# Adaptive-LayerNorm block with linear attention and top-two mixture-of-experts feed-forward

A Trainium2 kernel in raw Bass, and a series of changes to it. Each change is traced through the code, then its result is given.

The kernel first runs eight superblocks of 512 tokens. Each is normalised, transposed and modulated on the tensor, scalar and vector engines, and the softmaxed keys and queries are summed into a context. It then walks four groups of 1024 tokens that form the attention output, pick two experts per token and write token rows to expert lists in DRAM. Last, each expert runs its listed rows in blocks of 256 through two matrix products, and the results are added into the output by indirect DMA. Every engine has its own instruction stream and the streams meet only in counted semaphores, some of them primed with `TWO`, `FOUR`, `ONE` or `CREDIT`. Within the vector stream, `link` attaches an increment of `s_dve` to an instruction and waits for it before the next one is issued.

## The inputs

The reference program's inputs, by name, type and shape:

~~~text
L0_attn_x: float32 [1, 4096, 256]
L0_attn_w_qkv: float32 [256, 3072]
L0_attn_w_out: float32 [1024, 256]
L0_attn_b_out: float32 [256]
L0_ffn_Wg: float32 [256, 8]
L0_ffn_bg: float32 [8]
L0_ffn_W1: float32 [8, 256, 1024]
L0_ffn_b1: float32 [8, 1024]
L0_ffn_W2: float32 [8, 1024, 256]
L0_ffn_b2: float32 [8, 256]
L0_c: float32 [1, 256]
L0_wmod: float32 [256, 1536]
~~~

## The kernel

This version passes the check below. Parts that the changes do not touch are left out, as marked.

~~~python
from contextlib import ExitStack
import concourse.bass as bass
from concourse import mybir
F32 = mybir.dt.float32
F32R = mybir.dt.float32r
BF16 = mybir.dt.bfloat16
I32 = mybir.dt.int32
ALU = mybir.AluOpType
ACT = mybir.ActivationFunctionType
AX = mybir.AxisListType.X
P = 128
N = 4096
D = 256
C = D // P
HD = 1024
J = HD // P
DH = 64
TILES = N // P
ST = 4
SBN = TILES // ST
STOK = ST * P
E = 8
FH = 1024
M = FH // P
GT = 8
GROUPS = TILES // GT
BT = 256
BI = BT // P
CAP = N + BT
ROW = D + E + 1
MAXB = N // BT
EPS = 1e-5
SCALE = DH ** -0.5
BIG = 3.0e38
def bc(ap, axis, shape):
    return ap.unsqueeze(axis).to_broadcast(shape)
class Link:
    def __init__(self, eng, sem):
        self.eng, self.sem, self.base, self.n = eng, sem, 0, 0
    def link(self, ins):
        self.n += 1
        ins.then_inc(self.sem, 1)
        self.eng.wait_ge(self.sem, self.base + self.n)
    def link_apart(self, ins, turn):
        self.link(ins)
        self.eng.sem_inc(turn, 1)
    def enter(self, reg):
        self.reg = reg
        self.eng.reg_mov(reg, self.base + self.n)
        self.begin()
    def begin(self):
        self.n = 0
        self.base = self.eng.snap(self.reg, min_val=0, max_val=60000)
    def end(self):
        self.eng.reg_add(self.reg, self.reg, self.n)
        self.n = 0
def adaln_block(nc, x, w_qkv, w_out, b_out, Wg, bg, W1, b1, W2, b2, cvec, wmod, out):
    ctx = ExitStack()
    with ctx:
        def sb(name, shape, dt, stack=ctx):
            return stack.enter_context(nc.sbuf_tensor(name, shape, dt))
        def sem(name):
            return ctx.enter_context(nc.semaphore(name))
        ps = ctx.enter_context(nc.psum_tensor("ps", [P, 8, 512], F32))
# ... lines 65 to 183 left out
        lists = nc.dram_tensor("lists", [E * CAP, ROW], F32).ap()
        h_store = nc.dram_tensor("h_store", [SBN, 2, P, C, STOK], F32).ap()
# ... lines 186 to 275 left out
        TWO = 2
        FOUR = 4
        ONE = 1
        DMA2 = 32
        LISTED = 16 * 2 * GT
        G_END = 2 * LISTED
        CREDIT = 16
        KT, TR, CX = 4, 6, 7
        AT, RT, LG, RK = 0, 2, 4, 6
# ... lines 285 to 287 left out
        def three(pairs):
            ops = [(a, b) for (ah, al), (bh, bl) in pairs for a, b in ((ah, bh), (ah, bl), (al, bh))]
            return [(a, b, i == 0, i == len(ops) - 1) for i, (a, b) in enumerate(ops)]
        def superblocks(eng, body):
            with eng.Fori(0, SBN - 2) as s:
                body(s, True, True)
            body(SBN - 2, True, False)
            body(SBN - 1, False, False)
        def experts(eng, reg, body):
            def one(e, par, last):
                nb = eng.value_load(blocks[0:1, bass.ds(e, 1)], min_val=1, max_val=MAXB)
                body(e, par, nb, last)
            with eng.Fori(0, E // 2 - 1) as ep:
                one(ep * 2, 0, False)
                one(ep * 2 + 1, 1, False)
            one(E - 2, 0, False)
            one(E - 1, 1, True)
        def block_counter(eng, name):
            reg = eng.alloc_register(name)
            eng.reg_mov(reg, 0)
            return reg
        def now(eng, reg):
            return eng.snap(reg, min_val=0, max_val=N // BT * 2 + E)
        block = ctx.enter_context(nc.Block())
        @block.sync
        def _(sp):
            def wait_reg(s, value):
                sp.wait_ge(s, value)
                sp.sem_inc(s_turn, 1)
            for s in s_x1out:
                sp.sem_inc(s, CREDIT)
            sp.dma_start(c_rows[:, :], cvec.rearrange("a (c p) -> (a c) p", p=P)).then_inc(s_c, 16)
            sp.dma_start(b1_rows[:, :], b1.rearrange("e (m p) -> (e m) p", p=P)).then_inc(s_c, 16)
# ... lines 321 to 323 left out
            sp.dma_start(bo_bc[:, :], b_out.partition_broadcast(P)).then_inc(s_small, 16)
            sp.dma_start(bg_bc[:, :], bg.partition_broadcast(P)).then_inc(s_small, 16)
            sp.dma_start(wg_raw[:, :, :], Wg.rearrange("(c p) e -> p c e", p=P)).then_inc(s_small, 16)
            sp.dma_start(wv_raw[:, :, :], w_qkv[:, 2 * HD:3 * HD].rearrange("(c p) n -> p c n", p=P)).then_inc(s_fold_in, 16)
            sp.dma_start(wout_sb[:, :, :], w_out.rearrange("(j p) n -> p j n", p=P)).then_inc(s_fold_in, 16)
            def spread(s, load_next, reuse):
                if load_next:
                    wait_reg(s_xn, s + 1)
                    sp.dma_start(x_in[:, :, :], x_t[:, bass.ds((s + 1) * ST, ST), :]).then_inc(s_x, 16)
                if reuse:
                    wait_reg(s_kt, (s - 1) * J)
                wait_reg(s_hlo, (s + 1) * C)
                if s is 0 or s is 1:
                    par = s
                else:
                    par = s & 1
                sp.dma_start(h_k[:, bass.ds(par, 1), :, :, :].rearrange("p a b c t -> p (a b c t)").bitcast(F32),
                             h_q[:, :, :, :].rearrange("p b c t -> p (b c t)").bitcast(F32)).then_inc(s_hk, 16)
                sp.dma_start(h_store[bass.ds(s, 1), :, :, :, :].rearrange("a b p c t -> p (a b) (c t)"),
                             h_q[:, :, :, :].rearrange("p b c t -> p b (c t)").bitcast(F32)).then_inc(s_hst, 16)
            spread(0, True, False)
            spread(1, True, False)
            with sp.Fori(2, SBN - 1) as s:
                spread(s, True, True)
            spread(SBN - 1, False, True)
            sp.wait_ge(s_ctx, SBN * J + TWO)
            sp.wait_ge(s_acc, SBN * J + TWO)
            sp.wait_ge(s_qlo, TILES)
            sp.wait_ge(s_al, SBN * J)
            sp.wait_ge(s_hk, 16 * SBN)
            sp.wait_ge(s_hst, 16 * SBN)
            def load_group(g):
                par = g % 2
                if g >= 2:
                    sp.wait_ge(s_row, (g - 1) * GT)
                    sp.wait_ge(s_at, (g - 1) * GT)
                for part in range(2):
                    for u in range(2):
                        sp.dma_start(h_b[:, par, part, u, :, :].rearrange("p c t -> p (c t)").bitcast(F32),
                                     h_store[2 * g + u, part, :, :, :].rearrange("p c t -> p (c t)")).then_inc(s_hb[par], 16)
                sp.dma_start(x_b[:, par, :, :], x_t[:, g * GT:(g + 1) * GT, :]).then_inc(s_xb[par], 16)
# ... lines 365 to 370 left out
            for g in range(GROUPS):
                if 1 <= g < GROUPS - 1:
                    load_group(g + 1)
                for half in range(2):
                    sp.wait_ge(s_x1, g * GT + half * 4 + 4 + TWO)
                    t0 = g * GT + half * 4
                    sp.dma_start(out_t[:, t0:t0 + 4, :], x1[:, half * 4:half * 4 + 4, :]).then_inc(s_x1out[half], 16)
            sp.wait_ge(s_counts, 1)
            with sp.Fori(0, E) as e:
# ... lines 380 to 385 left out
            def load_rows(e, b):
                gv = now(sp, g)
                wait_reg(s_meta, gv + ONE)
                wait_reg(s_bt, gv + ONE)
                sp.dma_start(listed[:, :, :], lists[bass.ds(e * CAP + b * BT, BT), :].rearrange("(p i) c -> p i c", i=BI)).then_inc(s_rows, 16)
                sp.reg_add(g, g, 1)
            def expert(e, par, nb, last):
                if not last:
                    wait_reg(s_wlo, e + 1)
                    sp.dma_start(w1_raw[:, :, :], W1[bass.ds(e + 1, 1), :, :].rearrange("a (c p) n -> p (a c) n", p=P)).then_inc(s_wraw, 16)
                    sp.dma_start(w2_raw[:, :, :], W2[bass.ds(e + 1, 1), :, :].rearrange("a (m p) n -> p (a m) n", p=P)).then_inc(s_wraw, 16)
                with sp.Fori(0, nb) as b:
                    load_rows(e, b)
# ... lines 399 to 404 left out
        def _(pool):
# ... lines 406 to 424 left out
            pool.wait_ge(s_whqk, 1)
            pool.tensor_tensor(wqk_lo[:, :, 0:HD], wqk_raw[:, :, 0:HD], wqk_hi[:, :, 0:HD].bitcast(F32), ALU.subtract).then_inc(s_wlqk, 1)
            with pool.Fori(0, SBN) as s:
                for i in range(ST):
# ... lines 429 to 433 left out
                    pool.tensor_tensor(qh[:, :, 1, :], q_exp[:, i % 2, :].rearrange("p (j d) -> p j d", d=P),
                                       qh[:, :, 0, :].bitcast(F32), ALU.subtract).then_inc(s_qlo, 1)
            with pool.Fori(0, GROUPS // 2) as gg:
                for par in range(2):
                    pool.wait_ge(s_spot, gg * 2 + (par + 1 + TWO))
                    pool.sem_inc(s_turn_pool, 1)
                    for i in range(GT):
                        for k in range(2):
                            pool.indirect_dma_start(lists[:, :], bass.IndirectOffsetOnAxis(ap=spot_i[:, par, i, k:k + 1], axis=0),
                                                    rows[:, par, i, :], None).then_inc(s_list[par], 16)
                    if par == 1:
                        for q in range(2):
# ... lines 446 to 453 left out
            def expert(e, par, nb, last):
                if not last:
                    pool.wait_ge(s_whi, e * 2 + 3)
                    pool.tensor_tensor(w1_lo[1 - par][:, :, :], w1_raw[:, :, :], w1_hi[1 - par][:, :, :].bitcast(F32), ALU.subtract).then_inc(s_pool, 1)
                    pool.wait_ge(s_whi, e * 2 + 4)
                    pool.tensor_tensor(w2_lo[1 - par][:, :, :], w2_raw[:, :, :], w2_hi[1 - par][:, :, :].bitcast(F32), ALU.subtract).then_inc(s_wlo, 1)
                with pool.Fori(0, nb) as b:
                    gv = now(pool, g)
                    for i in range(BI):
                        pool.wait_ge(s_y, gv * 2 + (i + 1 + TWO))
                        pool.wait_ge(s_added, gv * 32 + (16 * i + DMA2))
                        pool.sem_inc(s_turn_pool, 1)
                        pool.indirect_dma_start(out[:, :], bass.IndirectOffsetOnAxis(ap=y_id[:, i:i + 1], axis=0),
                                                y[:, i, :], None, compute_op=ALU.add).then_inc(s_added, 16)
                    pool.reg_add(g, g, 1)
            experts(pool, g, expert)
# ... lines 470 to 472 left out
        def _(act):
# ... lines 474 to 476 left out
            def inverse_root(y, v, count):
                act.wait_ge(s_var, count)
                act.activation(y, v, ACT.Ln).then_inc(s_ln, 1)
                act.wait_ge(s_ln, count)
                act.activation(y, y, ACT.Exp, scale=-0.5).then_inc(s_rs, 1)
            def h_hi(s, c, buffers_used):
                act.wait_ge(s_xt, s * C + (c + 1))
                if buffers_used and c == 0:
                    act.wait_ge(s_q, s * ST)
                    act.wait_ge(s_hk, s * 16)
                    act.wait_ge(s_hst, s * 16)
                act.activation(h_q[:, 0, c, :], ps[:, c, :], ACT.Identity, bias=modc[:, 0, c:c + 1],
                               scale=modc[:, 1, c:c + 1]).then_inc(s_hhi, 1)
            def q_e(s, i):
                act.wait_ge(s_qs, s * ST + (i + 1))
                act.activation(q_exp[:, i % 2, :], q_exp[:, i % 2, :], ACT.Exp, scale=SCALE).then_inc(s_qe, 1)
            def q_hi(s, i):
                act.wait_ge(s_qn, s * ST + (i + 1))
                qh = q_hl[:, bass.ds(s & 1, 1), i, :, :, :].rearrange("p a j l d -> p (a j) l d")
                act.activation(qh[:, :, 0, :], q_exp[:, i % 2, :].rearrange("p (j d) -> p j d", d=P), ACT.Copy).then_inc(s_qhi, 1)
            inverse_root(ln_y[:, :], ln_v[:, :], 1)
            act.wait_ge(s_cTc, 1)
            act.activation(silu_t[:, :], silu_c[:, :], ACT.Exp, scale=-1.0).then_inc(s_silu_e, 1)
            act.wait_ge(s_modr, 1)
            for c in range(C):
                h_hi(0, c, False)
# ... lines 503 to 513 left out
            def body(s, more, more2):
                def k_e(j):
                    act.wait_ge(s_nm, s * J + (j + 1))
                    act.wait_ge(s_kT, s * J + (j - 1 + TWO))
                    act.activation(k_exp[:, j % 2, :], ps[:, KT + j % 2, :], ACT.Exp, bias=k_nmax[:, j:j + 1],
                                   accum_out=k_part[:, j:j + 1]).then_inc(s_ke, 1)
                    act.activation(k_alpha[:, j:j + 1], k_dm[:, j:j + 1], ACT.Exp).then_inc(s_al, 1)
                def k_h(j):
                    act.wait_ge(s_kT, s * J + (j + 1 + TWO))
                    act.wait_ge(s_ctx, s * J + (j - 1 + TWO))
                    act.activation(k_hi[:, j % 2, :, :].rearrange("p t e -> p (t e)"), ps[:, TR, :], ACT.Copy).then_inc(s_khi, 1)
# ... lines 525 to 548 left out
                    def root(i):
                        inverse_root(bn_y[:, i:i + 1], bn_v[:, i:i + 1], gg * 2 * GT + (par * GT + i + 1 + SBN))
# ... lines 551 to 561 left out
            def block_hi(n):
                act.wait_ge(s_bt, n + 1 + ONE)
                for c in range(C):
                    last = act.activation(xT_hi[:, c, :], ps[:, XTB, c * BT:(c + 1) * BT], ACT.Identity,
                                          bias=modc[:, 2, c:c + 1], scale=modc[:, 3, c:c + 1])
                last.then_inc(s_bhi, 1)
            block_hi(0)
            def expert(e, par, nb, last):
                with act.Fori(0, nb) as b:
                    gv = now(act, g)
                    for k in range(M // 2):
                        act.wait_ge(s_f1, gv * 4 + (k + 1))
                        act.wait_ge(s_hid, gv * 4 + (k + 1))
                        for m in (2 * k, 2 * k + 1):
                            ins = act.activation(hid[:, m, :], ps[:, k, (m % 2) * BT:(m % 2 + 1) * BT], ACT.Gelu_apprx_tanh,
                                                 bias=b1_col[:, bass.ds(e, 1), m])
                        ins.then_inc(s_gelu, 1)
                    block_hi(gv + 1)
                    act.reg_add(g, g, 1)
            experts(act, g, expert)
        @block.vector
        def _(dve):
            chain = Link(dve, s_dve)
            link = chain.link
            for s in (s_klo, s_acc, s_x1, s_lgs, s_spot, s_y):
                dve.sem_inc(s, TWO)
            dve.sem_inc(s_hid, FOUR)
            dve.sem_inc(s_meta, ONE)
            def newton(r, y, v, t):
                link(dve.tensor_tensor(t, y, y, ALU.mult))
                link(dve.tensor_tensor(t, t, v, ALU.mult))
                link(dve.tensor_scalar(t, t, -0.5, 1.5, ALU.mult, ALU.add))
                link(dve.tensor_tensor(r, y, t, ALU.mult))
            def variance(s):
                dve.wait_ge(s_x, s * 16 + 16)
                for t in range(ST):
                    last = dve.bn_stats(ln_s[:, t, :], x_in[:, t, :])
                chain.link_apart(last, s_turn_dve)
                if not (isinstance(s, int) and s == 0):
                    dve.wait_ge(s_xn, s)
                    dve.sem_inc(s_turn_dve, 1)
                for t in range(ST):
                    last = dve.bn_aggr(ln_a[:, t, :], ln_s[:, t, :])
                link(last)
                dve.tensor_scalar(ln_v[:, :], ln_a[:, :, 1], EPS, None, ALU.add).then_inc(s_var, 1)
            def normalise(s, reuse):
                dve.wait_ge(s_rs, s + 1)
                newton(ln_r[:, :], ln_y[:, :], ln_v[:, :], ln_t[:, :])
                if reuse:
                    dve.wait_ge(s_xt, s * C)
                for t in range(ST):
                    last = dve.tensor_scalar(xn[:, t, :], x_in[:, t, :], ln_a[:, t, 0:1], ln_r[:, t:t + 1], ALU.subtract, ALU.mult)
                last.then_inc(s_xn, 1)
            def h_lo(s, c):
                dve.wait_ge(s_hhi, s * C + (c + 1))
                if not (isinstance(s, int) and s * C + c == 0):
                    dve.wait_ge(s_hlo, s * C + c)
                link(dve.tensor_scalar(h_full[:, :], ps[:, c, :], modc[:, 1, c:c + 1], modc[:, 0, c:c + 1], ALU.mult, ALU.add))
                dve.tensor_tensor(h_q[:, 1, c, :], h_full[:, :], h_q[:, 0, c, :].bitcast(F32), ALU.subtract).then_inc(s_hlo, 1)
            def q_a(s, i, reuse):
                dve.wait_ge(s_q, s * ST + (i + 1))
                if reuse:
                    dve.wait_ge(s_qlo, s * ST + (i - 1))
                b = (i % 2) * 2
                q = ps[:, b:b + 2, :].rearrange("p b (h d) -> p (b h) d", d=DH)
                link(dve.tensor_reduce(q_max[:, i % 2, :], q, AX, ALU.max))
                dve.tensor_tensor(q_exp[:, i % 2, :].rearrange("p (h d) -> p h d", d=DH), q,
                                  bc(q_max[:, i % 2, :], 2, [P, 2 * J, DH]), ALU.subtract).then_inc(s_qs, 1)
            def q_b(s, i):
                dve.wait_ge(s_qe, s * ST + (i + 1))
                link(dve.tensor_reduce(q_sum[:, i % 2, :], q_exp[:, i % 2, :].rearrange("p (h d) -> p h d", d=DH), AX, ALU.add))
                dve.reciprocal(q_rec[:, i % 2, :], q_sum[:, i % 2, :]).then_inc(s_qr, 1)
# ... lines 634 to 637 left out
            dve.wait_ge(s_silu_e, 1)
            link(dve.tensor_scalar(silu_t[:, :], silu_t[:, :], 1.0, None, ALU.add))
            link(dve.reciprocal(silu_t[:, :], silu_t[:, :]))
            link(dve.tensor_tensor(silu_c[:, :], silu_c[:, :], silu_t[:, :], ALU.mult))
            dve.tensor_copy(silu_b[:, :, :], bc(silu_c[:, :], 2, [P, C, P])).then_inc(s_silu, 1)
            normalise(0, False)
            dve.memset(ctx_acc[:, :, :], 0.0)
            dve.memset(k_sum[:, :], 0.0)
            link(dve.memset(k_nmax[:, :], BIG))
            dve.wait_ge(s_mod, 1)
            link(dve.tensor_copy(modc[:, :, :].rearrange("p k c -> p (k c)"), ps[:, 1, 0:4 * C]))
            link(dve.tensor_scalar(modc[:, 1, :], modc[:, 1, :], 1.0, None, ALU.add))
            link(dve.tensor_scalar(modc[:, 3, :], modc[:, 3, :], 1.0, None, ALU.add))
            dve.tensor_copy(shift_b[:, :, :], bc(modc[:, 2, :], 2, [P, C, P])).then_inc(s_modr, 1)
            g2 = ps[:, 2, :].rearrange("p (k d) -> p k d", d=D)
            dve.tensor_scalar(gate_s[:, :, :], g2, 0.0, 2.0, ALU.is_ge, ALU.mult)
# ... lines 654 to 662 left out
            dve.wait_ge(s_whqk, 2)
            dve.tensor_tensor(wqk_lo[:, :, HD:2 * HD], wqk_raw[:, :, HD:2 * HD], wqk_hi[:, :, HD:2 * HD].bitcast(F32), ALU.subtract).then_inc(s_wlqk, 1)
            dve.wait_ge(s_small, 48)
            link(dve.tensor_tensor(bo_bc[:, :], bo_bc[:, :], gates[:, 0, :], ALU.mult))
# ... lines 667 to 672 left out
            variance(1)
            q_a(0, 0, False)
            normalise(1, True)
            q_a(0, 1, False)
            q_b(0, 0)
            q_a(0, 2, True)
            q_b(0, 1)
            q_a(0, 3, True)
            q_b(0, 2)
            for c in range(C):
                h_lo(1, c)
            q_b(0, 3)
            dve.wait_ge(s_wlqk, 2)
            dreg = dve.alloc_register("dve_chain")
            chain.enter(dreg)
            def body(s, more, more2):
                def k_m(j):
                    dve.wait_ge(s_kt, s * J + (j + 1))
                    link(dve.tensor_reduce(k_blk[:, j:j + 1], ps[:, KT + j % 2, :], AX, ALU.max, negate=True))
                    link(dve.scalar_tensor_tensor(k_dm[:, j:j + 1], k_blk[:, j:j + 1], k_nmax[:, j:j + 1], k_nmax[:, j:j + 1], ALU.min, ALU.subtract))
                    dve.tensor_tensor(k_nmax[:, j:j + 1], k_nmax[:, j:j + 1], k_blk[:, j:j + 1], ALU.min).then_inc(s_nm, 1)
                def k_l(j):
                    dve.wait_ge(s_khi, s * J + (j + 1))
                    dve.tensor_tensor(k_lo[:, j % 2, :, :].rearrange("p t e -> p (t e)"), ps[:, TR, :],
                                      k_hi[:, j % 2, :, :].rearrange("p t e -> p (t e)").bitcast(F32), ALU.subtract).then_inc(s_klo, 1)
                def acc(j):
                    dve.wait_ge(s_ctx, s * J + (j + 1 + TWO))
                    dve.wait_ge(s_al, s * J + (j + 1))
                    dve.wait_ge(s_acc, s * J + (j + TWO))
                    al = k_alpha[:, j:j + 1]
                    dve.scalar_tensor_tensor(k_sum[:, j:j + 1], k_sum[:, j:j + 1], al, k_part[:, j:j + 1], ALU.mult, ALU.add)
                    link(dve.scalar_tensor_tensor(ctx_t[:, :], ctx_acc[:, j, :], al, ps[:, CX, 0:P], ALU.mult, ALU.add))
                    dve.tensor_tensor(ctx_acc[:, j, :], ctx_t[:, :], ps[:, CX, P:2 * P], ALU.add).then_inc(s_acc, 1)
                for j in range(J):
                    k_m(j)
                    if j >= 1:
                        k_l(j - 1)
                    if j >= 2:
                        acc(j - 2)
                    if more:
                        for slot, step in ((0, lambda: q_a(s + 1, 0, True)), (1, lambda: q_a(s + 1, 1, True)),
# ... lines 714 to 727 left out
                acc(J - 1)
                if not isinstance(s, int) or more:
                    chain.end()
                    chain.begin()
            with dve.Fori(0, SBN - 2) as s:
                chain.begin()
                body(s, True, True)
            chain.begin()
            body(SBN - 2, True, False)
            body(SBN - 1, False, False)
            dve.wait_ge(s_acc, SBN * J + TWO)
            dve.wait_ge(s_khi, SBN * J)
            dve.wait_ge(s_qlo, TILES)
# ... lines 741 to 750 left out
            dve.wait_ge(s_const, 8)
            dve.tensor_copy(pad[:, :, ROW - 1].bitcast(I32), pad_id[:, :]).then_inc(s_pad, 1)
            dve.sem_inc(s_pad, 1)
            dve.wait_ge(s_fold, 1)
            link(dve.tensor_tensor(fold[:, :, :], ps[:, 4:6, 0:D], bc(gates[:, 0, :], 1, [P, C, D]), ALU.mult))
            link(dve.tensor_copy(fold_hi[:, :, :], fold[:, :, :]))
            dve.tensor_tensor(fold_lo[:, :, :], fold[:, :, :], fold_hi[:, :, :].bitcast(F32), ALU.subtract).then_inc(s_foldr, 1)
            def tile(gg, par, i):
                t = gg * 2 * GT + (par * GT + i)
                dve.wait_ge(s_at, t + 1)
                link(dve.tensor_tensor(x1[:, i, :], ps[:, AT + i % 2, 0:D], x_b[:, par, i, :], ALU.add))
                dve.sem_inc(s_x1, 1)
                chain.link_apart(dve.bn_stats(bn_s[:, :], x1[:, i, :]), s_turn_dve)
                link(dve.bn_aggr(bn_a[:, i, :], bn_s[:, :]))
                dve.tensor_scalar(bn_v[:, i:i + 1], bn_a[:, i, 1:2], EPS, None, ALU.add).then_inc(s_var, 1)
            def tile_rows(gg, par, i):
                dve.wait_ge(s_rs, gg * 2 * GT + (par * GT + i + 1 + SBN))
                one = slice(i, i + 1)
                newton(bn_r[:, one], bn_y[:, one], bn_v[:, one], bn_t[:, one])
                dve.tensor_scalar(rows[:, par, i, 0:D], x1[:, i, :], bn_a[:, i, 0:1], bn_r[:, one], ALU.subtract, ALU.mult).then_inc(s_row, 1)
            def route(gg, par):
                shape = [P, GT, E]
                g = gg * 2 + par
                dve.wait_ge(s_lg, (g + 1) * GT + TWO)
                link(dve.tensor_tensor(probs[:, :, :], ps[:, LG + par, 0:GT * E].rearrange("p (t e) -> p t e", e=E),
                                       bc(bg_bc[:, :], 1, shape), ALU.add))
                link(dve.tensor_reduce(red[:, :], probs[:, :, :], AX, ALU.max))
                dve.tensor_tensor(probs[:, :, :], probs[:, :, :], bc(red[:, :], 2, shape), ALU.subtract).then_inc(s_lgs, 1)
                dve.wait_ge(s_pe, g + 1)
                link(dve.tensor_reduce(red[:, :], probs[:, :, :], AX, ALU.add))
                link(dve.reciprocal(red[:, :], red[:, :]))
                link(dve.tensor_tensor(probs[:, :, :], probs[:, :, :], bc(red[:, :], 2, shape), ALU.mult))
                for k, p in ((0, probs), (1, rest)):
                    link(dve.tensor_reduce(red[:, :], p[:, :, :], AX, ALU.max))
                    link(dve.tensor_tensor(cand[:, :, :], p[:, :, :], bc(red[:, :], 2, shape), ALU.is_equal))
                    link(dve.tensor_tensor(cand[:, :, :], cand[:, :, :], bc(lane[:, :], 1, shape), ALU.mult))
                    link(dve.tensor_reduce(red[:, :], cand[:, :, :], AX, ALU.max))
                    link(dve.tensor_tensor(pick[:, k, :, :], cand[:, :, :], bc(red[:, :], 2, shape), ALU.is_equal))
                    if k == 0:
                        link(dve.scalar_tensor_tensor(rest[:, :, :], pick[:, 0, :, :], -4.0, probs[:, :, :], ALU.mult, ALU.add))
                link(dve.tensor_tensor(chosen[:, :, :], pick[:, 0, :, :], pick[:, 1, :, :], ALU.add))
                dve.tensor_copy(chosen_bf[:, 0:GT, :], chosen[:, :, :]).then_inc(s_ch, 1)
                dve.wait_ge(s_ch, g + 1)
                link(dve.tensor_tensor(chosen[:, :, :], probs[:, :, :], chosen[:, :, :], ALU.mult))
                link(dve.tensor_reduce(red[:, :], chosen[:, :, :], AX, ALU.add))
                link(dve.tensor_scalar(red[:, :], red[:, :], 1e-8, None, ALU.add))
                link(dve.reciprocal(red[:, :], red[:, :]))
                dve.tensor_tensor(rows[:, par, :, D:D + E], chosen[:, :, :], bc(red[:, :], 2, shape), ALU.mult)
                link(dve.tensor_copy(rows[:, par, :, ROW - 1].bitcast(I32), token_of[:, :]))
                link(dve.tensor_scalar(token_of[:, :], token_of[:, :], float(GT * P), None, ALU.add))
                dve.wait_ge(s_rk, g + 1)
                link(dve.tensor_tensor(spot[:, :, :], ps[:, RK + par, 0:GT * E].rearrange("p (t e) -> p t e", e=E),
                                       bc(list_next[:, :], 1, shape), ALU.add))
                link(dve.tensor_tensor(list_next[:, :], list_next[:, :], ps[:, RK + par, GT * E:(GT + 1) * E], ALU.add))
                for k in range(2):
                    link(dve.tensor_tensor(cand[:, :, :], spot[:, :, :], pick[:, k, :, :], ALU.mult))
                    link(dve.tensor_reduce(spot_k[:, k, :], cand[:, :, :], AX, ALU.add))
                dve.tensor_copy(spot_i[:, par, :, :].rearrange("p t k -> p k t"), spot_k[:, :, :]).then_inc(s_spot, 1)
            chain.end()
            with dve.Fori(0, GROUPS // 2) as gg:
                for par in range(2):
                    chain.begin()
                    dve.wait_ge(s_xb[par], gg * 16 + 16)
                    dve.wait_ge(s_free[par], gg + 1)
# ... lines 815 to 822 left out
                    route(gg, par)
                    chain.end()
            chain.begin()
            dve.wait_ge(s_b2, 16)
            dve.tensor_tensor(b2_bc[:, :, :], b2_bc[:, :, :], bc(gates[:, 1, :], 1, [P, E, D]), ALU.mult)
            def w_hi(par):
                dve.tensor_copy(w1_hi[par][:, :, :], w1_raw[:, :, :]).then_inc(s_whi, 1)
                link(dve.tensor_tensor(w2_raw[:, :, :], w2_raw[:, :, :], bc(gates[:, 1, :], 1, [P, M, D]), ALU.mult))
                dve.tensor_copy(w2_hi[par][:, :, :], w2_raw[:, :, :]).then_inc(s_whi, 1)
            link(dve.tensor_tensor(counts_f[:, :], list_next[:, :], list_start[:, :], ALU.subtract))
            link(dve.tensor_copy(counts[:, :], counts_f[:, :]))
            link(dve.tensor_scalar(counts_f[:, :], counts_f[:, :], float(BT - 1), None, ALU.add))
            link(dve.tensor_copy(blocks[:, :], counts_f[:, :]))
            link(dve.tensor_scalar(blocks[:, :], blocks[:, :], BT.bit_length() - 1, None, ALU.arith_shift_right))
            link(dve.tensor_scalar(blocks[:, :], blocks[:, :], 1, None, ALU.max))
            dve.sem_inc(s_counts, 1)
            dve.wait_ge(s_wraw, 32)
            w_hi(0)
            dve.wait_ge(s_whi, 2)
            dve.tensor_tensor(w1_lo[0][:, :, :], w1_raw[:, :, :], w1_hi[0][:, :, :].bitcast(F32), ALU.subtract)
            dve.tensor_tensor(w2_lo[0][:, :, :], w2_raw[:, :, :], w2_hi[0][:, :, :].bitcast(F32), ALU.subtract).then_inc(s_wlo, 1)
            g = block_counter(dve, "g_dve")
            for par in range(2):
                dve.wait_ge(s_list[par], G_END)
                dve.wait_ge(s_x1out[par], 16 * GROUPS + CREDIT)
            def block_lo(n):
                dve.wait_ge(s_bhi, n + 1)
                if not isinstance(n, int):
                    dve.wait_ge(s_blo, n)
                for c in range(C):
                    last = dve.tensor_scalar(xT_full[:, c, :], ps[:, XTB, c * BT:(c + 1) * BT], modc[:, 3, c:c + 1],
                                             modc[:, 2, c:c + 1], ALU.mult, ALU.add)
                link(last)
                dve.tensor_tensor(xT_lo[:, :, :], xT_full[:, :, :], xT_hi[:, :, :].bitcast(F32), ALU.subtract).then_inc(s_blo, 1)
            block_lo(0)
            chain.end()
            def expert(e, par, nb, last_expert):
                if not last_expert:
                    chain.begin()
                    dve.wait_ge(s_wraw, e * 32 + 64)
                    dve.wait_ge(s_f2, now(dve, g) * 2 + TWO)
                    w_hi(1 - par)
                    chain.end()
                with dve.Fori(0, nb) as b:
                    chain.begin()
                    gv = now(dve, g)
                    for k in range(M // 2):
                        dve.wait_ge(s_gelu, gv * 4 + (k + 1 + FOUR))
                        if k == 0:
                            dve.wait_ge(s_f2, gv * 2 + TWO)
                        m = slice(2 * k, 2 * k + 2)
                        link(dve.tensor_copy(hid_hi[:, m, :], hid[:, m, :]))
                        dve.tensor_tensor(hid_lo[:, m, :], hid[:, m, :], hid_hi[:, m, :].bitcast(F32), ALU.subtract).then_inc(s_hid, 1)
                        if k == 0:
                            dve.wait_ge(s_rows, gv * 16 + 16)
                            dve.wait_ge(s_added, gv * 32 + DMA2)
                            dve.tensor_copy(y_w[:, :, :], listed[:, :, D:D + E])
                            dve.tensor_copy(y_id[:, :], listed[:, :, ROW - 1].bitcast(I32)).then_inc(s_meta, 1)
                    def rows_out(i):
                        dve.wait_ge(s_f2, gv * 2 + (i + 1 + TWO))
                        dve.wait_ge(s_added, gv * 32 + (16 * i + 16))
                        link(dve.tensor_tensor(y[:, i, :], ps[:, Y0 + i, 0:D], b2_bc[:, bass.ds(e, 1), :].rearrange("p a d -> p (a d)"), ALU.add))
                        dve.tensor_scalar(y[:, i, :], y[:, i, :], y_w[:, i, bass.ds(e, 1)], None, ALU.mult).then_inc(s_y, 1)
                    rows_out(0)
                    block_lo(gv + 1)
                    rows_out(1)
                    chain.end()
                    dve.reg_add(g, g, 1)
            experts(dve, g, expert)
        @block.tensor
        def _(pe):
# ... lines 894 to 911 left out
            last.then_inc(s_mod, 1)
            def x_T(s, c, reuse):
                pe.wait_ge(s_xn, s + 1)
                if reuse:
                    pe.wait_ge(s_qs, s * ST - 1)
                for t in range(ST):
                    last = pe.transpose(ps[:, c, t * P:(t + 1) * P], xn[:, t, c * P:(c + 1) * P], ident[:, :])
                last.then_inc(s_xt, 1)
            def q_mm(s, i, reuse):
                if i == 0:
                    pe.wait_ge(s_hlo, s * C + C)
                if reuse:
                    pe.wait_ge(s_qs, s * ST + (i - 1))
                b = (i % 2) * 2
                tok = slice(i * P, (i + 1) * P)
                for half in range(2):
                    col = slice(half * 512, (half + 1) * 512)
                    for a, w, st, sp_ in three([((h_q[:, 0, c, tok], h_q[:, 1, c, tok]), (wqk_hi[:, c, col], wqk_lo[:, c, col])) for c in range(C)]):
                        last = pe.matmul(ps[:, b + half, :], a, w, start=st, stop=sp_)
                last.then_inc(s_q, 1)
            pe.wait_ge(s_cTc, 1)
            for c in range(C):
                x_T(0, c, False) if c == 0 else None
                if c == 1:
                    pe.wait_ge(s_modr, 1)
                    x_T(0, c, False)
            pe.wait_ge(s_small, 48)
            for c in range(C):
                last = pe.matmul(ps[:, 3, 0:E], shift_b[:, c, :], wg_raw[:, c, :], start=c == 0, stop=c == C - 1)
            last.then_inc(s_bgp, 1)
            pe.wait_ge(s_fold_in, 32)
            for half in range(2):
                for j in range(4 * half, 4 * half + 4):
                    for c in range(C):
                        last = pe.transpose(ps[:, 4 + j // 2, (j % 2) * D + c * P:(j % 2) * D + (c + 1) * P],
                                            wv_raw[:, c, j * P:(j + 1) * P], ident[:, :])
                last.then_inc(s_wvT, 1)
            pe.wait_ge(s_wlqk, 2)
# ... lines 950 to 952 left out
            for c in range(C):
                x_T(1, c, True)
            pe.wait_ge(s_wvTc, 2)
            def body(s, more, more2):
                def k_mm(j):
                    if j == 0:
                        pe.wait_ge(s_hk, s * 16 + 16)
                    pe.wait_ge(s_ke, s * J + (j - 1 + TWO))
                    col = slice(HD + j * P, HD + (j + 1) * P)
                    hk = [[h_k[:, bass.ds(s & 1, 1), l, c, :].rearrange("p a t -> p (a t)") for l in range(2)] for c in range(C)]
                    for w, a, st, sp_ in three([((wqk_hi[:, c, col], wqk_lo[:, c, col]), hk[c]) for c in range(C)]):
                        last = pe.matmul(ps[:, KT + j % 2, :], w, a, start=st, stop=sp_)
                    last.then_inc(s_kt, 1)
                def k_T(j):
                    pe.wait_ge(s_ke, s * J + (j + 1 + TWO))
                    pe.wait_ge(s_klo, s * J + (j + TWO))
                    for t in range(ST):
                        last = pe.transpose(ps[:, TR, t * P:(t + 1) * P], k_exp[:, j % 2, t * P:(t + 1) * P], ident[:, :])
                    last.then_inc(s_kT, 1)
                def c_mm(j):
                    if j == 0:
                        pe.wait_ge(s_qlo, s * ST + ST)
                    pe.wait_ge(s_klo, s * J + (j + 1 + TWO))
                    pe.wait_ge(s_acc, s * J + (j + TWO))
                    for t in range(ST):
                        q = q_hl[:, bass.ds(s & 1, 1), t, j, :, :].rearrange("p a l d -> p (a l d)")
# ... lines 979 to 1008 left out
            def attend(gg, par, i):
                t = gg * 2 * GT + (par * GT + i)
                if i == 0:
                    pe.wait_ge(s_hb[par], gg * 64 + 64)
                pe.wait_ge(s_x1, t - 1 + TWO)
                tok = slice((i % ST) * P, (i % ST + 1) * P)
                h = h_b[:, par, :, i // ST, :, :]
                for a, w, st, sp_ in three([((h[:, 0, c, tok], h[:, 1, c, tok]), (fold_hi[:, c, :], fold_lo[:, c, :])) for c in range(C)]):
                    last = pe.matmul(ps[:, AT + i % 2, 0:D], a, w, start=st, stop=sp_)
                last.then_inc(s_at, 1)
            with pe.Fori(0, GROUPS // 2) as gg:
                for par in range(2):
                    attend(gg, par, 0)
                    for i in range(GT):
# ... lines 1023 to 1027 left out
                        for c in range(C):
                            last = pe.transpose(ps[:, RT + i % 2, c * P:(c + 1) * P], rows[:, par, i, c * P:(c + 1) * P], ident[:, :])
                        last.then_inc(s_rT, 1)
                        pe.wait_ge(s_rTc, t + 1 + TWO)
# ... lines 1032 to 1036 left out
                        last.then_inc(s_lg, 1)
                    pe.wait_ge(s_ch, gg * 2 + (par + 1))
                    pe.wait_ge(s_spot, gg * 2 + (par - 1 + TWO))
                    pe.matmul(ps[:, RK + par, 0:(GT + 1) * E], before_bf[:, :], chosen_bf[:, :, :], start=True, stop=False)
                    for i in range(GT):
                        last = pe.matmul(ps[:, RK + par, (i + 1) * E:(GT + 1) * E], ones_bf[:, :],
                                         bc(chosen_bf[:, i, :], 1, [P, GT - i, E]), start=False, stop=i == GT - 1)
                    last.then_inc(s_rk, 1)
            pe.wait_ge(s_counts, 1)
            g = block_counter(pe, "g_pe")
            def block_T(n):
                pe.wait_ge(s_rows, n * 16 + 16)
                for c in range(C):
                    for i in range(BI):
                        last = pe.transpose(ps[:, XTB, c * BT + i * P:c * BT + (i + 1) * P], listed[:, i, c * P:(c + 1) * P], ident[:, :])
                last.then_inc(s_bt, 1)
            block_T(0)
            def expert(e, par, nb, last_expert):
                pe.wait_ge(s_wlo, e + 1)
                pe.sem_inc(s_turn_pe, 1)
                with pe.Fori(0, nb) as b:
                    gv = now(pe, g)
                    pe.wait_ge(s_blo, gv + 1)
                    for m in range(M):
                        k = m // 2
                        if m % 2 == 0:
                            pe.wait_ge(s_gelu, gv * 4 + (k + 1))
                        col = slice(m * P, (m + 1) * P)
                        for w, a, st, sp_ in three([((w1_hi[par][:, c, col], w1_lo[par][:, c, col]), (xT_hi[:, c, :], xT_lo[:, c, :])) for c in range(C)]):
                            last = pe.matmul(ps[:, k, (m % 2) * BT:(m % 2 + 1) * BT], w, a, start=st, stop=sp_)
                        if m % 2:
                            last.then_inc(s_f1, 1)
                    def second(i):
                        pe.wait_ge(s_y, gv * 2 + (i + 1))
                        r = slice(i * P, (i + 1) * P)
                        for m in range(M):
                            if i == 0 and m % 2 == 0:
                                pe.wait_ge(s_hid, gv * 4 + (m // 2 + 1 + FOUR))
                            for a, w, st, sp_ in three([((hid_hi[:, m, r], hid_lo[:, m, r]), (w2_hi[par][:, m, :], w2_lo[par][:, m, :]))]):
                                last = pe.matmul(ps[:, Y0 + i, 0:D], a, w, start=m == 0 and st, stop=m == M - 1 and sp_)
                        last.then_inc(s_f2, 1)
                    second(0)
                    block_T(gv + 1)
                    second(1)
                    pe.reg_add(g, g, 1)
            experts(pe, g, expert)
_INS = ['L0_attn_x', 'L0_attn_w_qkv', 'L0_attn_w_out', 'L0_attn_b_out', 'L0_ffn_Wg', 'L0_ffn_bg', 'L0_ffn_W1',
        'L0_ffn_b1', 'L0_ffn_W2', 'L0_ffn_b2', 'L0_c', 'L0_wmod']
def kernel(**inputs):
# ... lines 1086 to 1091 left out
    for name in _INS:
        a = _np.ascontiguousarray(inputs[name])
        arrays[f"in_{name}"] = a
        args.append(nc.dram_tensor(f"in_{name}", a.shape, _mybir.dt.from_np(a.dtype), kind="ExternalInput").ap())
    args.append(nc.dram_tensor("out", (N + BT, D), _mybir.dt.float32, kind="ExternalOutput").ap())
# ... lines 1097 to 1100 left out
~~~

## The check

Each version is built for the chip and then run in the instruction-level simulator with its race detector on. The run must end, and the outputs must be finite and agree with the reference within bounds. A version can fail by a data race (a PSUM bank conflict among them), a semaphore race, a deadlock, NaN or inf, wrong values, a read of memory that it has not written, or a refusal by the build. The simulator fills memory that was never written with NaN and refuses most reads of bytes that still belong to an earlier tile.

## Change 1, to the kernel above

~~~diff
--- before.py
+++ after.py
@@ -614,8 +614,6 @@
                 last.then_inc(s_xn, 1)
             def h_lo(s, c):
                 dve.wait_ge(s_hhi, s * C + (c + 1))
-                if not (isinstance(s, int) and s * C + c == 0):
-                    dve.wait_ge(s_hlo, s * C + c)
                 link(dve.tensor_scalar(h_full[:, :], ps[:, c, :], modc[:, 1, c:c + 1], modc[:, 0, c:c + 1], ALU.mult, ALU.add))
                 dve.tensor_tensor(h_q[:, 1, c, :], h_full[:, :], h_q[:, 0, c, :].bitcast(F32), ALU.subtract).then_inc(s_hlo, 1)
             def q_a(s, i, reuse):
@@ -689,7 +687,7 @@
                 def k_m(j):
                     dve.wait_ge(s_kt, s * J + (j + 1))
                     link(dve.tensor_reduce(k_blk[:, j:j + 1], ps[:, KT + j % 2, :], AX, ALU.max, negate=True))
-                    link(dve.scalar_tensor_tensor(k_dm[:, j:j + 1], k_blk[:, j:j + 1], k_nmax[:, j:j + 1], k_nmax[:, j:j + 1], ALU.min, ALU.subtract))
+                    dve.scalar_tensor_tensor(k_dm[:, j:j + 1], k_blk[:, j:j + 1], k_nmax[:, j:j + 1], k_nmax[:, j:j + 1], ALU.min, ALU.subtract)
                     dve.tensor_tensor(k_nmax[:, j:j + 1], k_nmax[:, j:j + 1], k_blk[:, j:j + 1], ALU.min).then_inc(s_nm, 1)
                 def k_l(j):
                     dve.wait_ge(s_khi, s * J + (j + 1))
~~~

The change removes the wait on `s_hlo` at the head of `h_lo` and issues the `k_dm` instruction in `k_m` without `link`. Two things are to be checked: whether the subtract of one `h_lo` call has finished reading `h_full` before the next call overwrites it, and whether the `k_dm` instruction has finished reading `k_nmax[:, j:j + 1]` before the following minimum overwrites it.

One call of `h_lo` issues two vector instructions. The `tensor_scalar` writes all 512 columns of `h_full` and is linked; the `tensor_tensor` then reads `h_full` and raises only `s_hlo`. In `for c in range(C): h_lo(1, c)` the call for `c = 1` now waits on `s_hhi` alone. The scalar engine raises `s_hhi` in `h_hi` after `act.wait_ge(s_xt, s * C + (c + 1))`, and its other waits stand only at `c == 0`, so that count says nothing about the subtract. The next `tensor_scalar` takes its inputs from `ps` and `modc`, never from `h_full`. The Trainium skill ("VectorE: DVE Perf Modes") says that the gap between vector instructions is no data fence and that one not held starts early. Nothing orders this write behind the subtract's read of `h_full`.

In `k_m` the minimum reads `k_nmax[:, j:j + 1]` and replaces it in place. It reads exactly the column that it overwrites, so that place likely raises no report. The race is on `h_full`, met before the superblock loop.

Verdict: it fails with a data race.

Result: the version failed with a data race.

~~~text
RaceCondition: Single-core race (core 0)
WRITE(h_full) without proper synchronization with prior op READ(h_full) which is DVE instruction #38, but this WRITE is only synchronized with DVE instructions through #37.
Prior Instruction I-1782 : DVE TensorTensor wait:S[s_dve]>=18 out=[dt.float32r@h_q_set+1024:[[2048, 128], [1, 512]]] in=[dt.float32@h_full_set:[[512, 128], [1, 512]], dt.float32@h_q_set:[[2048, 128], [1, 512]]] op=AluOpType.subtract  update:S[s_hlo]++1
[cut]
~~~

## Change 2, to the kernel above

This one passes the check and is taken as given; a later change starts from it.

~~~diff
--- before.py
+++ after.py
@@ -930,11 +930,9 @@
                         last = pe.matmul(ps[:, b + half, :], a, w, start=st, stop=sp_)
                 last.then_inc(s_q, 1)
             pe.wait_ge(s_cTc, 1)
-            for c in range(C):
-                x_T(0, c, False) if c == 0 else None
-                if c == 1:
-                    pe.wait_ge(s_modr, 1)
-                    x_T(0, c, False)
+            x_T(0, 0, False)
+            pe.wait_ge(s_modr, 1)
+            x_T(0, 1, False)
             pe.wait_ge(s_small, 48)
             for c in range(C):
                 last = pe.matmul(ps[:, 3, 0:E], shift_b[:, c, :], wg_raw[:, c, :], start=c == 0, stop=c == C - 1)
~~~

## Change 3, to the kernel above

~~~diff
--- before.py
+++ after.py
@@ -698,7 +698,6 @@
                 def acc(j):
                     dve.wait_ge(s_ctx, s * J + (j + 1 + TWO))
                     dve.wait_ge(s_al, s * J + (j + 1))
-                    dve.wait_ge(s_acc, s * J + (j + TWO))
                     al = k_alpha[:, j:j + 1]
                     dve.scalar_tensor_tensor(k_sum[:, j:j + 1], k_sum[:, j:j + 1], al, k_part[:, j:j + 1], ALU.mult, ALU.add)
                     link(dve.scalar_tensor_tensor(ctx_t[:, :], ctx_acc[:, j, :], al, ps[:, CX, 0:P], ALU.mult, ALU.add))
@@ -760,7 +759,7 @@
                 dve.wait_ge(s_at, t + 1)
                 link(dve.tensor_tensor(x1[:, i, :], ps[:, AT + i % 2, 0:D], x_b[:, par, i, :], ALU.add))
                 dve.sem_inc(s_x1, 1)
-                chain.link_apart(dve.bn_stats(bn_s[:, :], x1[:, i, :]), s_turn_dve)
+                link(dve.bn_stats(bn_s[:, :], x1[:, i, :]))
                 link(dve.bn_aggr(bn_a[:, i, :], bn_s[:, :]))
                 dve.tensor_scalar(bn_v[:, i:i + 1], bn_a[:, i, 1:2], EPS, None, ALU.add).then_inc(s_var, 1)
             def tile_rows(gg, par, i):
@@ -790,13 +789,12 @@
                         link(dve.scalar_tensor_tensor(rest[:, :, :], pick[:, 0, :, :], -4.0, probs[:, :, :], ALU.mult, ALU.add))
                 link(dve.tensor_tensor(chosen[:, :, :], pick[:, 0, :, :], pick[:, 1, :, :], ALU.add))
                 dve.tensor_copy(chosen_bf[:, 0:GT, :], chosen[:, :, :]).then_inc(s_ch, 1)
-                dve.wait_ge(s_ch, g + 1)
                 link(dve.tensor_tensor(chosen[:, :, :], probs[:, :, :], chosen[:, :, :], ALU.mult))
                 link(dve.tensor_reduce(red[:, :], chosen[:, :, :], AX, ALU.add))
                 link(dve.tensor_scalar(red[:, :], red[:, :], 1e-8, None, ALU.add))
                 link(dve.reciprocal(red[:, :], red[:, :]))
                 dve.tensor_tensor(rows[:, par, :, D:D + E], chosen[:, :, :], bc(red[:, :], 2, shape), ALU.mult)
-                link(dve.tensor_copy(rows[:, par, :, ROW - 1].bitcast(I32), token_of[:, :]))
+                dve.tensor_copy(rows[:, par, :, ROW - 1].bitcast(I32), token_of[:, :])
                 link(dve.tensor_scalar(token_of[:, :], token_of[:, :], float(GT * P), None, ALU.add))
                 dve.wait_ge(s_rk, g + 1)
                 link(dve.tensor_tensor(spot[:, :, :], ps[:, RK + par, 0:GT * E].rearrange("p (t e) -> p t e", e=E),
~~~

The change drops the `s_acc` wait in `acc` and the `s_ch` wait in `route`, uses plain `link` for `bn_stats`, and issues the copy of `token_of` into `rows` unlinked. Two things are to be checked: whether the copy into `chosen_bf` has finished reading `chosen` before `chosen` is overwritten, and whether the copy into `rows` has finished reading `token_of` before `token_of` is advanced.

The copy into `chosen_bf` reads the 8 × 8 elements of `chosen` in each partition and raises `s_ch`, which the tensor engine still awaits by `pe.wait_ge(s_ch, gg * 2 + (par + 1))`. The multiply behind it has `chosen` as an input and as its output. The view of `chosen` that the multiply overwrites is exactly the one that it and the copy read, so the overwrite likely raises no report.

The copy into `rows` reads `token_of`. The next `tensor_scalar` reads `token_of` too and adds `float(GT * P)`, 1024, in place, so it also overwrites exactly the view that it reads. That `tensor_scalar` is linked, so the copy ahead of it is complete before `s_spot` is raised, and the Pool scatters of `rows` wait on `s_spot`.

`bn_stats` keeps the `s_dve` wait inside `link`. For `ctx_t`, `c_mm(j)` starts behind `pe.wait_ge(s_acc, s * J + (j + TWO))`, and `acc(j)` waits on `s_ctx` for that product, so the earlier `acc` is complete.

Verdict: it passes the check.

Result: the version passed the check.

## Change 4, on top of change 2

This one passes the check and is taken as given; later changes start from it.

~~~diff
--- before.py
+++ after.py
@@ -333,10 +333,7 @@
                 if reuse:
                     wait_reg(s_kt, (s - 1) * J)
                 wait_reg(s_hlo, (s + 1) * C)
-                if s is 0 or s is 1:
-                    par = s
-                else:
-                    par = s & 1
+                par = s & 1
                 sp.dma_start(h_k[:, bass.ds(par, 1), :, :, :].rearrange("p a b c t -> p (a b c t)").bitcast(F32),
                              h_q[:, :, :, :].rearrange("p b c t -> p (b c t)").bitcast(F32)).then_inc(s_hk, 16)
                 sp.dma_start(h_store[bass.ds(s, 1), :, :, :, :].rearrange("a b p c t -> p (a b) (c t)"),
~~~

## Change 5, on top of change 4

~~~diff
--- before.py
+++ after.py
@@ -686,7 +686,7 @@
                 def k_m(j):
                     dve.wait_ge(s_kt, s * J + (j + 1))
                     link(dve.tensor_reduce(k_blk[:, j:j + 1], ps[:, KT + j % 2, :], AX, ALU.max, negate=True))
-                    link(dve.scalar_tensor_tensor(k_dm[:, j:j + 1], k_blk[:, j:j + 1], k_nmax[:, j:j + 1], k_nmax[:, j:j + 1], ALU.min, ALU.subtract))
+                    dve.scalar_tensor_tensor(k_dm[:, j:j + 1], k_blk[:, j:j + 1], k_nmax[:, j:j + 1], k_nmax[:, j:j + 1], ALU.min, ALU.subtract)
                     dve.tensor_tensor(k_nmax[:, j:j + 1], k_nmax[:, j:j + 1], k_blk[:, j:j + 1], ALU.min).then_inc(s_nm, 1)
                 def k_l(j):
                     dve.wait_ge(s_khi, s * J + (j + 1))
@@ -695,7 +695,6 @@
                 def acc(j):
                     dve.wait_ge(s_ctx, s * J + (j + 1 + TWO))
                     dve.wait_ge(s_al, s * J + (j + 1))
-                    dve.wait_ge(s_acc, s * J + (j + TWO))
                     al = k_alpha[:, j:j + 1]
                     dve.scalar_tensor_tensor(k_sum[:, j:j + 1], k_sum[:, j:j + 1], al, k_part[:, j:j + 1], ALU.mult, ALU.add)
                     link(dve.scalar_tensor_tensor(ctx_t[:, :], ctx_acc[:, j, :], al, ps[:, CX, 0:P], ALU.mult, ALU.add))
~~~

The change issues the `k_dm` instruction in `k_m` without `link` and removes the wait on `s_acc` from `acc`. Two things are to be checked: whether the previous `acc` has finished reading `ctx_t` before the next one overwrites it, and whether the `k_dm` instruction has finished reading `k_nmax[:, j:j + 1]` before the following minimum overwrites it.

`acc` writes `ctx_t` in a linked instruction and reads it in the addition that raises `s_acc`, a semaphore primed with `TWO`. `acc(j)` still waits for `s_ctx` at `s * J + (j + 1 + TWO)`, the count of context product `j` in bank `CX`. `c_mm(j)` starts that product behind `pe.wait_ge(s_acc, s * J + (j + TWO))`. For `s = 0`, `j = 3` this is 5: the priming of 2 plus the additions of `acc(0)`, `acc(1)` and `acc(2)`. The earlier read of `ctx_t` is therefore complete when `acc(j)` writes it.

The `k_dm` instruction reads `k_nmax[:, j:j + 1]`. The minimum behind it takes the same column as an input and writes it in place. The column that it overwrites is exactly the one that it and `k_dm` read, so the overwrite likely raises no report. The minimum also raises `s_nm`, and the scalar engine reads `k_dm` only after `act.wait_ge(s_nm, s * J + (j + 1))`. `k_blk` comes from the reduce, which is still linked.

Verdict: it passes the check.

Result: the version passed the check.

## Change 6, on top of change 4

~~~diff
--- before.py
+++ after.py
@@ -757,7 +757,7 @@
                 dve.wait_ge(s_at, t + 1)
                 link(dve.tensor_tensor(x1[:, i, :], ps[:, AT + i % 2, 0:D], x_b[:, par, i, :], ALU.add))
                 dve.sem_inc(s_x1, 1)
-                chain.link_apart(dve.bn_stats(bn_s[:, :], x1[:, i, :]), s_turn_dve)
+                link(dve.bn_stats(bn_s[:, :], x1[:, i, :]))
                 link(dve.bn_aggr(bn_a[:, i, :], bn_s[:, :]))
                 dve.tensor_scalar(bn_v[:, i:i + 1], bn_a[:, i, 1:2], EPS, None, ALU.add).then_inc(s_var, 1)
             def tile_rows(gg, par, i):
@@ -787,7 +787,6 @@
                         link(dve.scalar_tensor_tensor(rest[:, :, :], pick[:, 0, :, :], -4.0, probs[:, :, :], ALU.mult, ALU.add))
                 link(dve.tensor_tensor(chosen[:, :, :], pick[:, 0, :, :], pick[:, 1, :, :], ALU.add))
                 dve.tensor_copy(chosen_bf[:, 0:GT, :], chosen[:, :, :]).then_inc(s_ch, 1)
-                dve.wait_ge(s_ch, g + 1)
                 link(dve.tensor_tensor(chosen[:, :, :], probs[:, :, :], chosen[:, :, :], ALU.mult))
                 link(dve.tensor_reduce(red[:, :], chosen[:, :, :], AX, ALU.add))
                 link(dve.tensor_scalar(red[:, :], red[:, :], 1e-8, None, ALU.add))
~~~

The change links `bn_stats` in `tile` with plain `link` instead of `link_apart`, and removes the vector engine's wait on `s_ch` in `route`. Two things are to be checked: whether `bn_aggr` reads `bn_s` only after `bn_stats` has completed, with no `s_turn_dve` increment between them, and whether the copy into `chosen_bf` has finished reading `chosen` before the multiply overwrites it.

`link` attaches an increment of `s_dve` to `bn_stats`, adds 1 to `self.n` and issues `self.eng.wait_ge(self.sem, self.base + self.n)`. `link_apart` makes that same call through `self.link(ins)` and puts the `s_turn_dve` increment after the wait. `tile` therefore still counts three links, for the addition into `x1`, `bn_stats` and `bn_aggr`. An increment attached to an engine instruction fires at its completion, so `bn_aggr` is issued when `bn_s` is fully written.

In `route` the copy into `chosen_bf` reads `chosen`, whose sum was linked, and raises `s_ch`. The multiply that follows is `tensor_tensor(chosen[:, :, :], probs[:, :, :], chosen[:, :, :], ALU.mult)`: it reads `chosen` and writes it in place. The view that it overwrites is exactly the one that it and the copy read, so the overwrite likely raises no report. The copy is to take the 0/1 choices, before any weight replaces them. The tensor engine keeps `pe.wait_ge(s_ch, gg * 2 + (par + 1))` ahead of its matmuls on `chosen_bf`.

Verdict: it passes the check.

Result: the version passed the check.
